# A change to a kernel

A Trainium2 kernel in raw Bass. Each change is traced through the code before it is run; then its result is given, and at the end why.

## The inputs

From the reference program:

~~~python
kernel_name = 'mk_sandwich_d2_jaxref_r8_45d5af'
~~~

The reference program's inputs, by name, type and shape:

~~~text
L0_attn_x: float32 [1, 2048, 256]
L0_attn_W_d_q: float32 [85, 256]
L0_attn_b_d_q: float32 [85]
L0_attn_q_norm_g: float32 [85]
L0_attn_q_norm_b: float32 [85]
L0_attn_W_u_q: float32 [256, 85]
L0_attn_b_u_q: float32 [256]
L0_attn_W_d_kv: float32 [136, 256]
L0_attn_b_d_kv: float32 [136]
L0_attn_kv_norm_g: float32 [128]
L0_attn_kv_norm_b: float32 [128]
L0_attn_W_u_kv: float32 [384, 128]
L0_attn_b_u_kv: float32 [384]
L0_attn_W_o: float32 [256, 256]
L0_attn_b_o: float32 [256]
L0_ffn_w_gate: int8 [256, 1024]
L0_ffn_w_up: int8 [256, 1024]
L0_ffn_w_down: int8 [1024, 256]
L0_ffn_s_gate: float32 [1024]
L0_ffn_s_up: float32 [1024]
L0_ffn_s_down: float32 [256]
L1_attn_w_qkv: float32 [768, 256]
L1_attn_b_qkv: float32 [768]
L1_attn_w_out: float32 [256, 256]
L1_attn_b_out: float32 [256]
L1_ffn_w_gate: int8 [256, 1024]
L1_ffn_w_up: int8 [256, 1024]
L1_ffn_w_down: int8 [1024, 256]
L1_ffn_s_gate: float32 [1024]
L1_ffn_s_up: float32 [1024]
L1_ffn_s_down: float32 [256]
~~~

## The kernel

This version passes the check below. Parts that the changes do not touch are left out, as marked.

~~~python
from contextlib import ExitStack
from collections import namedtuple
import numpy as np
import concourse.bass as bass
from concourse import mybir
ALU = mybir.AluOpType
ACT = mybir.ActivationFunctionType
AX = mybir.AxisListType
F32 = mybir.dt.float32
BF16 = mybir.dt.bfloat16
F16 = mybir.dt.float16
I8 = mybir.dt.int8
P = 128
T = 2048
C = 256
NT = T // P
KC = C // P
H = 16
DH = C // H
DQ = C // 3
DKV = C // 2
# ... lines 22 to 26 left out
CH = 512
NCH = T // CH
TPC = CH // P
HG = 4
NG = H // HG
Q_PARTS = (0, 0, 0, 1, 1, 2)
K_PARTS = (0, 1, 2, 0, 1, 0)
STACK_RUNS = ((0, 3), (3, 2), (5, 1))
HALF = 2
TH = T // HALF
CPH = NCH // HALF
NSTACK = DH * len(Q_PARTS)
NM = 3
KROWS = NSTACK + NM
VW = DH + 1
MASKED = -3.0e38
SCALE = 1.0 / DH ** 0.5
COLS = {"q_g": 0, "q_b": 1, "kv_g": 2, "kv_b": 3, "b_uq": 4, "b_uq_swap": 6, "b_kn": 8, "b_kr": 9,
        "b_qk1": 10, "s_gate": (14, 30), "s_up": (22, 38),
        "cos": 46, "sin": 48}
NCOLS = 50
ROWS = {"b_down": (0, DQ + DKV), "b_v": ((213, 256), (725, 256)), "b_o": ((469, 256), (981, 256)),
        "s_down": ((1237, 256), (1493, 256))}
NROWS = 1749
PB = 5
# ... lines 52 to 57 stand in the diff
def plan_attention():
    steps = STEP_ORDER
    n_steps = len(steps)
    s_units = [(n, h, r, c) for n, (_, Q) in enumerate(steps) for h in range(HG) for r in range(TPC)
               for c in range(Q + 1)]
    kts = [list(range(TPC * Q, TPC * Q + TPC)) + list(range(TPC * Q)) for _, Q in steps]
    t_list = [(n, i, kt, hp) for n in range(n_steps) for i, kt in enumerate(kts[n]) for hp in range(2)]
    pv_list = [(n, i, kt) for n in range(n_steps) for i, kt in enumerate(kts[n])]
    size = [sum(HG * (TPC * Q + r + 1) for r in range(TPC)) for _, Q in steps]
    upto = [sum(size[:n]) for n in range(n_steps + 1)] + [sum(size)]
    s_done = t_done = 0
    order = []
    pe = dve = act = pool = 0.0
    ring_free = [0.0] * RING
    m_parts, m_rows, evac, exp_end, t_end = {}, {}, {}, {}, {}
    pair_free = [0.0] * 2
    v_free = 0.0
# ... lines 75 to 81 stand in the diff
        if si < len(s_units) and s_units[si][0] < mt + 2:
            g = steps[s_units[si][0]][0]
            if g < 2 or g - 2 in t_end:
                n = t_list[ti][0] if ti < len(t_list) else n_steps - 1
                target = upto[n + 1] + (upto[n + 2] - upto[n + 1]) * (t_done - upto[n]) / size[n] + min(
                    LEAD, (upto[n_steps] - t_done) / LEAD_REST)
                cand.append((2 if s_done < target else 5, max(ring_free[ring % RING], t_end[g - 2] + LOAD_NS if g >= 2 else 0), "S"))
        if pi < len(pv_list) and pi in exp_end:
            n, i, kt = pv_list[pi]
            if i > 0 or n == 0 or n - 1 in evac:
# ... lines 92 to 98 stand in the diff
        pe = max(pe, ready)
        if kind == "S":
            n, h, r, c = s_units[si]
            g, Q = steps[n]
            width = CH if c < Q else P * (r + 1)
            pe += width / 2.4 + 6
            dve = max(dve, pe + PE_LAT) + width / 0.96 + DVE_NS
            ring_free[ring % RING] = dve + SEM_NS
            si += 1
            s_done += width // P
            last = si == len(s_units) or s_units[si][0] != n
            order.append(Step("S", n, g, Q, h=h, r=r, c=c, last=last, ring=ring))
            ring += 1
            if last:
                dve += 150
                pool = max(pool, dve + 100) + 900
                m_parts[n] = pool + 100
        elif kind == "MT":
            g, Q = steps[mt]
# ... lines 118 to 124 left out
        elif kind == "YT":
            g, Q = steps[yt]
# ... lines 127 to 132 left out
        elif kind == "T":
            n, i, kt, hp = t_list[ti]
            g, Q = steps[n]
            diag = kt >= TPC * Q
            off = P * (kt - TPC * Q) if diag else 0
# ... lines 138 to 141 left out
            last = i == len(kts[n]) - 1 and hp == 1
# ... lines 143 to 153 left out
        else:
            n, i, kt = pv_list[pi]
            g, Q = steps[n]
            diag = kt >= TPC * Q
            off = P * (kt - TPC * Q) if diag else 0
            sel_used += diag
            pe += 4 * (CH - off) / 2.4 * 1.08
            last = i == len(kts[n]) - 1
            order.append(Step("PV", n, g, Q, kt=kt, off=off, first=i == 0, last=last, j=pi,
                              sel=sel_used if diag else None))
# ... lines 164 to 168 left out
def build_program(nc, D, out):
    STEPS, ORDER = plan_attention()
    NSTEP = len(STEPS)
    RING_N = sum(1 for o in ORDER if o.ring is not None)
    T_N = sum(1 for o in ORDER if o.kind == "T")
    PV_N = sum(1 for o in ORDER if o.kind == "PV")
    SEL_N = max(o.sel for o in ORDER if o.kind == "PV" and o.sel is not None)
    MT_RING = {o.n: o.ring for o in ORDER if o.kind == "MT"}
    YT_RING = {o.n: o.ring for o in ORDER if o.kind == "YT"}
    LAST_T = {o.g: o.k for o in ORDER if o.kind == "T"}
    LAST_PV = {o.g: o.j for o in ORDER if o.kind == "PV"}
    with ExitStack() as ctx:
        def sb(name, shape, dt):
            return ctx.enter_context(nc.sbuf_tensor(name, shape, dt))
        def sem(name):
            return ctx.enter_context(nc.semaphore(name))
        X = sb("X", [P, NT, C], F32)
# ... lines 186 to 189 left out
        q_stack = sb("q_stack", [P, 2, HALF, HG, TH], BF16)
        k_stack = sb("k_stack", [P, 2, HALF, HG, TH], BF16)
# ... lines 192 to 196 left out
        ident = sb("ident", [P, P], F32)
        zeros = sb("zeros", [1, P], BF16)
        ident_bf = sb("ident_bf", [P, P], BF16)
        causal = sb("causal", [P, CH], F32)
        rem = sb("rem", [P, 2, CH], F32)
        parts = sb("parts", [P, PB, 3, CH], BF16)
        y_chunk = sb("y_chunk", [P, 2, CH], F32)
        m_tile = sb("m_tile", [P, 2, HG * TPC, NCH], F32)
        neg_max = sb("neg_max", [P, 2, HG * TPC], F32)
        m_rem = sb("m_rem", [P, 2, HG * TPC], F32)
        m_parts = sb("m_parts", [P, 2, P], BF16)
        m_rows = sb("m_rows", [NM * HG * TPC, 2, P], BF16)
        recip = sb("recip", [P, TPC, HG], F32)
# ... lines 210 to 214 left out
        ps = ctx.enter_context(nc.psum_tensor("ps", [P, 8, 512], F32))
        XT = region_a[:].rearrange("p (k t) -> p k t", k=KC)
        Y = region_a[:].rearrange("p (i c) -> p i c", i=NT)
        x16 = region_a[:].bitcast(F16).rearrange("p (s k t) -> p s k t", s=2, k=KC)
        V = region_v[:].rearrange("p (i c) -> p i c", i=NT)
        v_stage = region_vst[:].rearrange("p (b i h w) -> p b i h w", b=2, i=NT, h=HG)
        probs = region_p[:].rearrange("p (s h q) -> p s h q", s=SLOTS, h=HG)
# ... lines 222 to 244 left out
        psT = ps[:, 0:4, :].rearrange("p (b h) q -> p b h q", b=2)
        RING0, PV_BANK = 4, 7
# ... lines 247 to 267 left out
        SPLIT = ("u_ps", "hi", "rem", "mid", "lo", "v_ps", "v_sb")
        proj = [Sems("proj0", *SPLIT, "rot", "down_ps", "down_sb", "stat", "var", "std", "rstd", "z", "zt_ps", "zq_sb",
                     "zkv_sb"), Sems("proj1", *SPLIT)]
        parts_stored = [[sem(f"parts_stored{L}{b}") for b in range(PB)] for L in range(2)]
        stack_in = [[sem(f"stack{L}{b}") for b in range(2)] for L in range(2)]
        stack_half = [sem(f"stack_half{L}") for L in range(2)]
        s = Sems("att", "ring_filled", "ring_free", "negmax", "mparts", "t_filled", "exp_done", "selected",
                 "pv_done", "y_evac", "rcp", "v_staged", "v_ones")
        mrows_in = [sem(f"mrows_in{i}") for i in range(2)]
        MROWS_N = 16 * HG * (NSTEP // 2)
        oproj = [Sems(f"oproj{L}", "yt_ps", "yt_sb", "o_ps", "o_sb", "st") for L in range(2)]
        ffn = [Sems(f"ffn{L}", "gu_ps", "gate", "fuse", "rem", "lo", "down", "evac", "st") for L in range(2)]
        UNITS = [
            [(kind, 0, c) for c in range(NCH) for kind in ("kr", "q", "kn")] + [("q", 1, c) for c in range(NCH)],
            [("qk", m, c) for c in range(NCH) for m in (0, 2)] + [("qk", m, c) for c in range(NCH) for m in (1, 3)],
        ]
# ... lines 284 to 289 stand in the diff
            n = VU // (NU - EARLY[L])
            return range((u - EARLY[L]) * n, (u - EARLY[L] + 1) * n)
        def unit_dram(L, u):
            kind, m, c = UNITS[L][u]
            if kind == "qk":
                kind, m = ("q", m) if m < 2 else ("k", m - 2)
            half, ts = c // CPH, slice(c % CPH * CH, (c % CPH + 1) * CH)
            if kind in ("kn", "kr"):
                d = slice(0, DN) if kind == "kn" else slice(DN, DH)
                return D["k_parts0"][half, :, d, :, ts].rearrange("s d h t -> (d h) s t")
            return D["q_parts" if kind == "q" else "k_parts1"][m, half, :, :, :, ts].rearrange("s d h t -> (d h) s t")
        KPH = NT // HALF
# ... lines 302 to 307 left out
        def unit_bias(L, u):
            kind, m, c = UNITS[L][u]
            return {"kr": col("b_kr"), "q": col("b_uq", at=m), "kn": col("b_kn"), "qk": col("b_qk1", at=m)}[kind]
# ... lines 311 to 315 left out
        def q_at(o):
            return o.Q % CPH * CH
        block = ctx.enter_context(nc.Block())
        @block.sync
        def _(sp):
            xin = D["x"].rearrange("(i p) c -> p i c", p=P)
            for g in range(4):
                sp.dma_start(X[:, 4 * g:4 * g + 4, :], xin[:, 4 * g:4 * g + 4, :]).then_inc(x_in[g], 16)
            for L in range(2):
                def stack_dmas(g, halves=range(HALF)):
                    dmas = []
                    h0 = g % 2 * HG
                    for half in halves:
                        for first, n in STACK_RUNS:
                            rows_ = slice(first * DH, (first + n) * DH)
                            part = Q_PARTS[first]
                            src = D["q_parts"][g // 2, half, part:part + 1, :, h0:h0 + HG, :]
                            dmas.append((q_stack[rows_, g % 2, half, :, :].rearrange("p h t -> p (h t)"),
                                         src.rearrange("s d h t -> s d (h t)").broadcast_to([n, DH, HG * TH])))
                            src = (D["k_parts0"][half, 0:n, :, g * HG:(g + 1) * HG, :] if L == 0 else
# ... lines 336 to 357 left out
                for o in ORDER:
                    if o.kind == "MT":
                        sp.wait_ge(s.ring_free, L * RING_N + o.ring + 1)
                        for h in range(HG):
                            dst = q_stack[NSTACK:KROWS, o.g % 2, o.Q // CPH, h, q_at(o):q_at(o) + CH].rearrange(
                                "m (r t) -> m r t", r=TPC)
                            src = m_rows[h * NM * TPC:(h + 1) * NM * TPC, o.n % 2, :]
                            sp.dma_start(dst, src).then_inc(mrows_in[o.n % 2], 16)
                    if o.kind == "T" and o.k == LAST_T[o.g] and o.g + 2 < NG:
                        sp.wait_ge(s.t_filled, L * T_N + o.k + 1)
# ... lines 368 to 370 left out
            for g in range(4):
                sp.wait_ge(turn[4].added, 4 * g + 4)
                sp.dma_start(out.rearrange("(i p) c -> p i c", p=P)[:, 4 * g:4 * g + 4, :],
                             X[:, 4 * g:4 * g + 4, :]).then_inc(out_stored, 16)
            sp.wait_ge(out_stored, 64)
        @block.gpsimd
        def _(pool):
            def load_weights(L):
# ... lines 379 to 385 left out
                else:
                    pool.wait_ge(oproj[0].o_ps, NT // 2)
# ... lines 388 to 396 left out
            pool.dma_start(rows[:], D["rows"].broadcast_to([P, NROWS])).then_inc(rows_in, 16)
            pool.dma_start(rotary, D["rotary"].broadcast_to([P, 2 * C])).then_inc(rows_in, 16)
            load_weights(0)
            load_ffn(0)
            nc.gpsimd.memset(k_stack[NSTACK:KROWS, :, :, :, :], 1.0).then_inc(ones_done, 1)
            pool.wait_ge(ones_done, 1)
            def split_lo(L, u):
                pool.wait_ge(proj[L].mid, u + 1)
                nc.gpsimd.tensor_tensor(parts[:, u % PB, 2, :], rem[:, u % 2, :], parts[:, u % PB, 1, :],
                                        ALU.subtract).then_inc(proj[L].lo, 1)
            def add_residual(k, i):
                pool.wait_ge(turn[k].normed, i + 1)
                nc.gpsimd.tensor_tensor(X[:, i, :], X[:, i, :], A[:, i, :], ALU.add).then_inc(turn[k].added, 1)
            def stage_ones(L):
                nc.gpsimd.memset(v_stage[:, :, :, :, DH:VW], 1.0).then_inc(s.v_ones, 1)
            for L in range(2):
                if L == 0:
# ... lines 414 to 428 stand in the diff
                        mp = m_parts[:, o.n % 2, 0:NM * HG * TPC].rearrange("p (h s r) -> p s h r", s=NM, h=HG)
                        c0 = 4 * (L * NSTEP + o.n)
                        pool.wait_ge(s.negmax, L * NSTEP + o.n + 1)
                        if o.n >= 2:
                            pool.wait_ge(s.ring_filled, L * RING_N + MT_RING[o.n - 2] + 1)
                        nc.gpsimd.tensor_copy(mp[:, 0, :, :], nm).then_inc(s.mparts, 1)
                        pool.wait_ge(s.mparts, c0 + 1)
                        nc.gpsimd.tensor_tensor(mr, nm, mp[:, 0, :, :], ALU.subtract).then_inc(s.mparts, 1)
                        pool.wait_ge(s.mparts, c0 + 2)
# ... lines 438 to 443 stand in the diff
                        nc.gpsimd.affine_select(out=blk, in_=blk, compare_op=ALU.is_ge, fill=0.0, base=0,
                                                pattern=[[0, HG], [1, P]], channel_multiplier=-1
                                                ).then_inc(s.selected, 1)
                    if o.kind == "PV" and o.j == LAST_PV[o.g] and o.g + 2 < NG:
                        pool.wait_ge(s.pv_done, L * PV_N + o.j + 1)
                        stage_values(o.g + 2)
                for i in range(NT):
                    add_residual(1 + 2 * L, i)
                if L == 0:
                    load_weights(1)
                for u in range(NCH * NI):
                    c, i = divmod(u, NI)
                    pool.wait_ge(ffn[L].rem, u + 1)
# ... lines 457 to 468 left out
        def _(act):
# ... lines 470 to 477 left out
            def move_transposed(k, b):
                for u in range(2 * b, 2 * b + 2):
                    act.wait_ge(turn[k].tpose, u + 1)
                    src = ps[:, t_bank(k, u), :].rearrange("p (k t) -> p k t", k=KC)
                    if k % 2 == 0:
                        nc.scalar.copy(XT[:, :, u * 2 * P:(u + 1) * 2 * P], src).then_inc(turn[k].moved_a, 1)
                    else:
                        nc.scalar.copy(x16[:, 0, :, u * 2 * P:(u + 1) * 2 * P], src).then_inc(turn[k].moved_a, 1)
            def convert_ffn(L):
                act.wait_ge(wraw_in[L], 48)
                if L == 1:
                    act.wait_ge(ffn[0].down, NCH * NI)
                n = KC * INTER
                for k in range(3):
                    nc.scalar.copy(w_ffn[:, k * n:(k + 1) * n], w_raw[:, k * n:(k + 1) * n]).then_inc(wffn_done[L], 1)
            def split_hi(L, u):
# ... lines 494 to 500 stand in the diff
                nc.scalar.copy(parts[:, u % PB, 1, :], rem[:, u % 2, :]).then_inc(proj[L].mid, 1)
            act.dma_start(ident[:], D["ident"]).then_inc(ident_in, 16)
            act.dma_start(cols[:], D["cols"]).then_inc(consts_in, 16)
            act.dma_start(ident_bf[:], D["ident_bf"]).then_inc(consts_in, 16)
            act.dma_start(causal[:], D["causal"]).then_inc(consts_in, 16)
            act.wait_ge(setup_done, 4)
            act.wait_ge(consts_in, 48)
            for L in range(2):
                if L == 0:
                    for b in range(NCH):
# ... lines 511 to 513 left out
                else:
                    for b in range(NCH - 1):
                        move_transposed(2, b)
                    sqrt_residual(2, NCH - 1)
                move_transposed(2 * L, NCH - 1)
                def chunk_scalar(what, c):
# ... lines 520 to 524 left out
                    else:
                        act.wait_ge(p.zt_ps, c + 1)
                        nc.scalar.activation(cq_t[0:DQ, c * CH:(c + 1) * CH], ps[0:DQ, 6, :], ACT.Identity,
                                             scale=col("q_g", n=DQ), bias=col("q_b", n=DQ)).then_inc(p.zq_sb, 1)
# ... lines 529 to 536 left out
                for o in ORDER:
                    if o.kind == "T":
                        act.wait_ge(s.t_filled, L * T_N + o.k + 1)
                        if o.j >= SLOTS:
                            act.wait_ge(s.pv_done, L * PV_N + o.j - SLOTS + 1)
                        nc.scalar.activation(probs[:, o.j % SLOTS, 2 * o.hp:2 * o.hp + 2, o.off:CH],
                                             psT[:, o.k % 2, :, o.off:CH], ACT.Exp, scale=SCALE).then_inc(s.exp_done, 1)
                    if o.kind == "PV" and o.last:
                        act.wait_ge(s.pv_done, L * PV_N + o.j + 1)
# ... lines 546 to 588 left out
        def _(dve):
# ... lines 590 to 598 left out
            def normalize_branch(k, b):
# ... lines 600 to 602 left out
                nc.vector.reciprocal(rstd[:, bs, 0], std[:, bs, 0]).then_inc(tn.rstd_done, 1)
                dve.wait_ge(tn.rstd_done, b + 1)
                for i in range(TPC * b, TPC * (b + 1)):
                    nc.vector.tensor_scalar(A[:, i, :], A[:, i, :], mv[:, i, 0, 0:1], rstd[:, i, 0:1], ALU.subtract,
                                            ALU.mult).then_inc(tn.normed, 1)
            def stats_residual(k, b):
                if k == 0:
                    dve.wait_ge(x_in[b], 16)
                stats_of(X, b, 1, turn[k].var2, turn[k].stats2, turn[k].added if k > 0 else None)
            def normalize_residual(k, b):
# ... lines 613 to 615 left out
                nc.vector.reciprocal(rstd[:, bs, 1], std[:, bs, 1]).then_inc(tn.rstd2, 1)
                dve.wait_ge(tn.rstd2, b + 1)
                for i in range(TPC * b, TPC * (b + 1)):
                    nc.vector.tensor_scalar(A[:, i, :], X[:, i, :], mv[:, i, 1, 0:1], rstd[:, i, 1:2], ALU.subtract,
                                            ALU.mult).then_inc(tn.xhat, 1)
            def low_parts(k, b):
                for u in range(2 * b, 2 * b + 2):
                    dve.wait_ge(turn[k].moved_a, u + 1)
                    sl = slice(u * 2 * P, (u + 1) * 2 * P)
                    nc.vector.tensor_tensor(x16[:, 1, :, sl], ps[:, t_bank(k, u), :].rearrange("p (k t) -> p k t", k=KC),
                                            x16[:, 0, :, sl], ALU.subtract).then_inc(turn[k].moved_v, 1)
            def unit_rem(L, u):
                p = proj[L]
# ... lines 629 to 642 stand in the diff
            nc.vector.memset(ps[:, PV_BANK, :], 0.0).then_inc(setup_done, 1)
            for L in range(2):
                p = proj[L]
                if L == 0:
                    for b in range(NCH):
                        stats_residual(0, b)
                        if b > 0:
                            normalize_residual(0, b - 1)
                else:
                    normalize_residual(2, NCH - 2)
                    normalize_branch(2, NCH - 1)
                    stats_residual(2, NCH - 1)
                normalize_residual(2 * L, NCH - 1)
                if L == 0:
# ... lines 657 to 659 left out
                    for a, r in ((w_uq, rotary[0:DQ, 0:C]), (w_uq_swap, rotary[0:DQ, C:2 * C])):
                        nc.vector.tensor_tensor(a, a, r, ALU.mult).then_inc(p.rot, 1)
                    for a, name in (("b_uq", "cos"), ("b_uq_swap", "sin")):
                        nc.vector.tensor_tensor(col(a, 2), col(a, 2), col(name, 2), ALU.mult).then_inc(p.rot, 1)
                    dve.wait_ge(p.rot, 4)
                    nc.vector.tensor_tensor(w_uq, w_uq, w_uq_swap, ALU.add).then_inc(p.rot, 1)
# ... lines 666 to 668 left out
                    dve.wait_ge(turn[0].tpose, NT // 2)
                    halves = tuple(enumerate((slice(0, DQ), slice(DQ, DQ + DKV))))
                    def chunk_down(c):
                        first, end = TPC * c, TPC * (c + 1)
                        for i in range(first, end + 2):
                            if i < end:
                                dve.wait_ge(p.down_ps, i + 1)
                                nc.vector.tensor_tensor(c_down[:, i, :], ps[:, 4 + i % 2, 0:DQ + DKV], row("b_down"),
                                                        ALU.add).then_inc(p.down_sb, 1)
                            if first <= i - 1 < end:
                                dve.wait_ge(p.down_sb, i)
# ... lines 680 to 685 left out
                    def chunk_z(c):
                        bs = slice(TPC * c, TPC * (c + 1))
                        dve.wait_ge(p.std, c + 1)
                        nc.vector.reciprocal(rstd[:, bs, :], std[:, bs, :]).then_inc(p.rstd, 1)
                        dve.wait_ge(p.rstd, c + 1)
                        for i in range(TPC * c, TPC * (c + 1)):
                            for w, cs in halves:
                                nc.vector.tensor_scalar(c_down[:, i, cs], c_down[:, i, cs], mv[:, i, w, 0:1],
                                                        rstd[:, i, w:w + 1], ALU.subtract, ALU.mult).then_inc(p.z, 1)
                    def chunk_ckv(c):
                        dve.wait_ge(p.zt_ps, c + 1)
                        nc.vector.tensor_scalar(ckv_t[:, c * CH:(c + 1) * CH], ps[:, 7, :], col("kv_g"),
                                                col("kv_b"), ALU.mult, ALU.add).then_inc(p.zkv_sb, 1)
                    chunk = {"down": chunk_down, "z": chunk_z, "c": chunk_ckv}
                for u in range(NU):
# ... lines 701 to 745 stand in the diff
                    for i in range(TPC * b, TPC * (b + 1)):
                        if i % 2 == 0:
                            dve.wait_ge(q.o_ps, i // 2 + 1)
                        nc.vector.tensor_tensor(A[:, i, :], ps[:, 2 + i // 2 % 2, i % 2 * C:(i % 2 + 1) * C],
                                                row("b_o", L), ALU.add).then_inc(q.o_sb, 1)
                    stats_of(A, b, 0, q.st, turn[k1].stats_done, q.o_sb)
                o_value(0)
                o_value(1)
                normalize_branch(k1, 0)
# ... lines 755 to 763 left out
                def down_out(c):
                    dve.wait_ge(f.down, NI * (c + 1))
                    for t in range(TPC):
                        i = TPC * c + t
                        nc.vector.tensor_tensor(A[:, i, :], ps[:, 4 + t // 2, t % 2 * C:(t % 2 + 1) * C], row("s_down", L),
                                                ALU.mult).then_inc(f.evac, 1)
                    stats_of(A, c, 0, f.st, turn[2 + 2 * L].stats_done, f.evac)
                for u in range(NCH * NI):
# ... lines 772 to 775 left out
                    nc.vector.scalar_tensor_tensor(fuse_r[:, u % 3, :], ps[:, 2 + u % 2, :], col("s_up", layer=L, at=i),
                                                   gate_r[:, u % 2, :], ALU.mult, ALU.mult).then_inc(f.fuse, 1)
                    dve.wait_ge(f.fuse, u + 1)
                    nc.vector.tensor_tensor(frem_r[:, u % 3, :], fuse_r[:, u % 3, :], fuse_hi[:, u % 3, :],
                                            ALU.subtract).then_inc(f.rem, 1)
# ... lines 781 to 794 left out
                down_out(NCH - 1)
            normalize_branch(4, NCH - 1)
        @block.tensor
        def _(pe):
            def transpose_batch(k, b):
                for u in range(2 * b, 2 * b + 2):
                    if k % 2 == 1 and u >= 2:
                        pe.wait_ge(turn[k].moved_v, u - 1)
                    for t in range(2):
                        i = 2 * u + t
                        pe.wait_ge(turn[k].xhat, i + 1)
                        for kc in range(KC):
                            ins = pe.transpose(ps[:, t_bank(k, u), kc * 2 * P + t * P:kc * 2 * P + (t + 1) * P],
                                               A[:, i, kc * P:(kc + 1) * P], ident[:])
                    ins.then_inc(turn[k].tpose, 1)
            def mm(o, a, b, first, last):
                return pe.matmul(o, a, b, start=first, stop=last)
# ... lines 812 to 821 stand in the diff
                elif kind == "q":
                    pe.wait_ge(p.zq_sb, c + 1)
                    pe.wait_ge(p.rot, 6)
                    ins = mm(ps[:, b, :], w_uq[:, m * P:(m + 1) * P], cq_t[0:DQ, cs], True, True)
                elif kind == "kn":
                    pe.wait_ge(p.zkv_sb, c + 1)
                    ins = mm(ps[:, b, :], w_kn, ckv_t[:, cs], True, True)
                else:
# ... lines 830 to 835 stand in the diff
                    pe.wait_ge(p.zkv_sb, NCH)
                if v >= 2:
# ... lines 838 to 844 stand in the diff
                        ins = mm(o, ckv_t[:, ts], w_v0, True, True)
                    else:
                        for kc in range(KC):
                            ins = mm(o, XT[:, kc, ts], w_qkv[:, kc, 2 * C:3 * C], kc == 0, kc == KC - 1)
                ins.then_inc(p.v_ps, 1)
            pe.wait_ge(ident_in, 16)
            pe.wait_ge(setup_done, 4)
            for L in range(2):
                p = proj[L]
                for b in range(NCH - L):
                    transpose_batch(2 * L, b)
                pe.wait_ge(w_in[L], 16 * (7 if L == 0 else 2))
                if L == 0:
                    pe.wait_ge(turn[0].moved_a, NT // 2)
                def chunk_tensor(what, c):
                    p = proj[0]
                    for i in range(TPC * c, TPC * (c + 1)):
                        if what == "down":
                            if i >= 2:
                                pe.wait_ge(p.down_sb, i - 1)
                            for kc in range(KC):
                                ins = mm(ps[:, 4 + i % 2, 0:DQ + DKV], XT[:, kc, i * P:(i + 1) * P], w_down[:, kc, :],
                                         kc == 0, kc == KC - 1)
                            ins.then_inc(p.down_ps, 1)
                        else:
                            if i == TPC * c and c > 0:
                                pe.wait_ge(p.zq_sb, c)
                                pe.wait_ge(p.zkv_sb, c)
                            t = i - TPC * c
                            pe.wait_ge(p.z, 2 * i + 2)
                            pe.transpose(ps[0:DQ, 6, t * P:(t + 1) * P], c_down[:, i, 0:DQ], ident[:])
                            ins = pe.transpose(ps[:, 7, t * P:(t + 1) * P], c_down[:, i, DQ:DQ + DKV], ident[:])
                    if what == "zt":
                        ins.then_inc(p.zt_ps, 1)
# ... lines 879 to 891 stand in the diff
                    pe.wait_ge(consts_in, 48)
# ... lines 893 to 951 stand in the diff
                def o_transpose(u):
                    if u >= 2:
                        pe.wait_ge(q.yt_sb, u - 1)
                    for t in range(2):
                        for kc in range(KC):
                            ins = pe.transpose(ps[:, u % 2, (2 * t + kc) * P:(2 * t + kc + 1) * P],
                                               Y[:, 2 * u + t, kc * P:(kc + 1) * P], ident[:])
                    ins.then_inc(q.yt_ps, 1)
                o_transpose(0)
                for u in range(NT // 2):
                    if u + 1 < NT // 2:
# ... lines 963 to 966 left out
                    for t in range(2):
                        for kc in range(KC):
                            ins = mm(ps[:, 2 + u % 2, t * C:(t + 1) * C], y_t[:, u % 2, 2 * t + kc, :], w_o[:, kc, :],
                                     kc == 0, kc == KC - 1)
                    ins.then_inc(q.o_ps, 1)
# ... lines 972 to 975 left out
                def down(u):
# ... lines 977 to 983 left out
                    for t in range(TPC):
                        for k, part in enumerate((fuse_hi, frem_hi, flo_r)):
                            ins = mm(ps[:, 4 + t // 2, t % 2 * C:(t % 2 + 1) * C], part[:, u % 3, t * P:(t + 1) * P],
                                     w_dn[:, i, :], False, i == NI - 1 and k == 2 and t % 2 == 1)
                    ins.then_inc(f.down, 1)
                for u in range(NCH * NI):
# ... lines 990 to 994 left out
                    for w, bank in ((w_gate, u % 2), (w_up, 2 + u % 2)):
                        for kc in range(KC):
                            for k in range(2):
                                ins = mm(ps[:, bank, :], w[:, kc, i * P:(i + 1) * P],
# ... lines 999 to 1008 left out
def kernel(**inputs):
# ... lines 1010 to 1035 left out
    for L in range(2):
# ... lines 1037 to 1059 left out
    D = {k: nc.dram_tensor(f"in_{k}", v.shape, mybir.dt.from_np(v.dtype), kind="ExternalInput").ap()
         for k, v in arrays.items()}
    for name, shape in (("q_parts", (2, HALF, 3, DH, H // 2, TH)), ("k_parts0", (HALF, 3, DH, H, TH)),
                        ("k_parts1", (2, HALF, 3, DH, H // 2, TH))):
        D[name] = nc.dram_tensor(name, shape, BF16, kind="Internal").ap()
# ... lines 1065 to 1068 left out
~~~

## The check

Each version is built for the chip and then run in the instruction-level simulator with its race detector on. The run must end, and the outputs must be finite and agree with the reference within bounds. A version can fail by a data race, a semaphore race, a deadlock, NaN or inf, wrong values, a read of memory that it has not written, or a refusal by the build. The simulator fills memory that was never written with NaN and refuses most reads of bytes that still belong to an earlier tile.

## Change 1, to the kernel above

~~~diff
--- before.py
+++ after.py
@@ -52,6 +52,7 @@
 RING = 3
 SLOTS = 3
 PE_LAT, SEM_NS, DVE_NS, LOAD_NS = 160, 80, 70, 20000
+EARLY_S = 32
 STEP_ORDER = [(g, Q) for g in range(NG) for Q in (range(NCH) if g % 2 == 0 else reversed(range(NCH)))]
 LEAD, LEAD_REST = 280, 3
 Step = namedtuple("Step", "kind n g Q h r c kt off first last hp ring k j sel", defaults=(None,) * 14)
@@ -75,7 +76,7 @@
     ring = k = si = mt = yt = ti = pi = sel = sel_used = 0
     while yt < n_steps:
         cand = []
-        if mt < n_steps and mt in m_parts:
+        if mt < n_steps and mt in m_parts and si >= EARLY_S:
             cand.append((0, max(m_parts[mt], ring_free[ring % RING]), "MT"))
         if yt in evac:
             cand.append((1, max(evac[yt], ring_free[ring % RING]), "YT"))
@@ -92,7 +93,7 @@
                 cand.append((4.5, max(exp_end[pi], v_free if i == 0 else 0), "PV"))
         if ti < len(t_list):
             n, i, kt, hp = t_list[ti]
-            if n in m_rows and ti // 2 < pi + SLOTS:
+            if n in m_rows and ti // 2 < pi + SLOTS and si >= EARLY_S:
                 cand.append((4, max(m_rows[n], pair_free[k % 2]), "T"))
         ready_now = [x for x in cand if x[1] <= pe + 1]
         _, ready, kind = min(ready_now) if ready_now else min(cand, key=lambda x: (x[1], x[0]))
@@ -284,6 +285,9 @@
         NU = 16
         VU = NT // 2
         EARLY = (12, 8)
+        def scores_after(L, u):
+            n = EARLY_S // (NU - EARLY[L])
+            return ORDER[(u - EARLY[L]) * n:(u - EARLY[L] + 1) * n] if u >= EARLY[L] else []
         def v_after(L, u):
             if u < EARLY[L]:
                 return range(0)
@@ -414,15 +418,10 @@
                     stage_ones(0)
                 for u in range(NU):
                     split_lo(L, u)
-                pool.wait_ge(proj[L].v_sb, VU)
-                if L == 1:
-                    stage_ones(1)
                 def stage_values(g):
                     nc.gpsimd.tensor_copy(v_stage[:, g % 2, :, :, 0:DH],
                                           V[:, :, g * HG * DH:(g + 1) * HG * DH].rearrange("p i (h d) -> p i h d", h=HG)
                                           ).then_inc(s.v_staged, 1)
-                stage_values(0)
-                stage_values(1)
                 for o in ORDER:
                     if o.kind == "S" and o.last:
                         nm, mr = (m[:, o.n % 2, :].rearrange("p (h r) -> p h r", h=HG) for m in (neg_max, m_rem))
@@ -438,6 +437,12 @@
                         nc.gpsimd.tensor_copy(mp[:, 1, :, :], mr).then_inc(s.mparts, 1)
                         pool.wait_ge(s.mparts, c0 + 3)
                         nc.gpsimd.tensor_tensor(mp[:, 2, :, :], mr, mp[:, 1, :, :], ALU.subtract).then_inc(s.mparts, 1)
+                        if o.n == 0:
+                            pool.wait_ge(proj[L].v_sb, VU)
+                            if L == 1:
+                                stage_ones(1)
+                            stage_values(0)
+                            stage_values(1)
                     if o.kind == "T" and o.first and o.hp == 1:
                         pool.wait_ge(s.exp_done, L * T_N + o.k + 1)
                         blk = probs[:, o.j % SLOTS, :, o.off:o.off + P]
@@ -494,7 +499,7 @@
                 act.wait_ge(proj[L].u_ps, u + 1)
                 if u >= PB:
                     act.wait_ge(parts_stored[L][u % PB], 16 * (u // PB))
-                nc.scalar.activation(parts[:, u % PB, 0, :], ps[:, u % 4, :], ACT.Identity,
+                nc.scalar.activation(parts[:, u % PB, 0, :], ps[:, u % 3, :], ACT.Identity,
                                      bias=unit_bias(L, u)).then_inc(proj[L].hi, 1)
             def split_mid(L, u):
                 act.wait_ge(proj[L].rem, u + 1)
@@ -629,14 +634,52 @@
                 dve.wait_ge(p.hi, u + 1)
                 if u >= 2:
                     dve.wait_ge(p.lo, u - 1)
-                nc.vector.scalar_tensor_tensor(rem[:, u % 2, :], ps[:, u % 4, :], unit_bias(L, u), parts[:, u % PB, 0, :],
+                nc.vector.scalar_tensor_tensor(rem[:, u % 2, :], ps[:, u % 3, :], unit_bias(L, u), parts[:, u % PB, 0, :],
                                                ALU.add, ALU.subtract).then_inc(p.rem, 1)
             def v_value(L, v):
                 dve.wait_ge(proj[L].v_ps, v + 1)
                 for t in range(2):
-                    ins = nc.vector.tensor_tensor(V[:, 2 * v + t, :], ps[:, 6 + v % 2, t * C:(t + 1) * C],
+                    ins = nc.vector.tensor_tensor(V[:, 2 * v + t, :], ps[:, (3, 7)[v % 2], t * C:(t + 1) * C],
                                                   row("b_v", L), ALU.add)
                 ins.then_inc(proj[L].v_sb, 1)
+            def attend(L, orders):
+                base = L * RING_N
+                for o in orders:
+                    if o.kind == "S":
+                        n = CH if o.c < o.Q else P * (o.r + 1)
+                        if o.h == o.r == o.c == 0 and o.n >= 2:
+                            dve.wait_ge(s.negmax, L * NSTEP + o.n - 1)
+                        dve.wait_ge(s.ring_filled, base + o.ring + 1)
+                        scores = ps[:, RING0 + o.ring % RING, 0:n]
+                        maximum = m_tile[:, o.n % 2, o.h * TPC + o.r, o.c:o.c + 1]
+                        if o.c < o.Q:
+                            nc.vector.tensor_reduce(maximum, scores, AX.X, ALU.max).then_inc(s.ring_free, 1)
+                        else:
+                            nc.vector.tensor_tensor_reduce(scores, scores, causal[:, CH - n:CH], 1.0, MASKED, ALU.add,
+                                                           ALU.max, maximum).then_inc(s.ring_free, 1)
+                        if o.last:
+                            dve.wait_ge(s.ring_free, base + o.ring + 1)
+                            if o.n >= 2:
+                                dve.wait_ge(s.mparts, 4 * (L * NSTEP + o.n - 1))
+                            nc.vector.tensor_reduce(neg_max[:, o.n % 2, :], m_tile[:, o.n % 2, :, 0:o.Q + 1], AX.X,
+                                                    ALU.max, negate=True).then_inc(s.negmax, 1)
+                    if o.kind == "MT":
+                        dve.wait_ge(s.ring_filled, base + o.ring + 1)
+                        if o.n >= 2:
+                            dve.wait_ge(mrows_in[o.n % 2], L * MROWS_N + 16 * HG * (o.n // 2))
+                        src = ps[0:NM * HG * TPC, RING0 + o.ring % RING, 0:P // 2].bitcast(BF16)
+                        nc.vector.tensor_copy(m_rows[:, o.n % 2, :], src).then_inc(s.ring_free, 1)
+                    if o.kind == "YT":
+                        dve.wait_ge(s.ring_filled, base + o.ring + 1)
+                        y4 = ps[:, RING0 + o.ring % RING, :].rearrange("p (r h w) -> p r h w", r=TPC, h=HG)
+                        if o.n >= 1:
+                            dve.wait_ge(s.ring_free, base + YT_RING[o.n - 1] + 1)
+                        nc.vector.reciprocal(recip[:], y4[:, :, :, DH]).then_inc(s.rcp, 1)
+                        dve.wait_ge(s.rcp, L * NSTEP + o.n + 1)
+                        dst = Y[:, TPC * o.Q:TPC * (o.Q + 1), o.g * HG * DH:(o.g + 1) * HG * DH]
+                        nc.vector.tensor_tensor(dst.rearrange("p r (h d) -> p r h d", h=HG), y4[:, :, :, 0:DH],
+                                                recip[:].rearrange("p r (h o) -> p r h o", o=1)
+                                                .broadcast_to([P, TPC, HG, DH]), ALU.mult).then_inc(s.ring_free, 1)
             nc.vector.memset(m_parts[:], 0.0).then_inc(setup_done, 1)
             nc.vector.memset(eps[:], EPS).then_inc(setup_done, 1)
             nc.vector.memset(zeros[:], 0.0).then_inc(setup_done, 1)
@@ -701,45 +744,10 @@
                     for what, c in before(L, DVE_BEFORE, u):
                         chunk[what](c)
                     unit_rem(L, u)
+                    attend(L, scores_after(L, u))
                     for v in v_after(L, u):
                         v_value(L, v)
-                base = L * RING_N
-                for o in ORDER:
-                    if o.kind == "S":
-                        n = CH if o.c < o.Q else P * (o.r + 1)
-                        if o.h == o.r == o.c == 0 and o.n >= 2:
-                            dve.wait_ge(s.negmax, L * NSTEP + o.n - 1)
-                        dve.wait_ge(s.ring_filled, base + o.ring + 1)
-                        scores = ps[:, RING0 + o.ring % RING, 0:n]
-                        maximum = m_tile[:, o.n % 2, o.h * TPC + o.r, o.c:o.c + 1]
-                        if o.c < o.Q:
-                            nc.vector.tensor_reduce(maximum, scores, AX.X, ALU.max).then_inc(s.ring_free, 1)
-                        else:
-                            nc.vector.tensor_tensor_reduce(scores, scores, causal[:, CH - n:CH], 1.0, MASKED, ALU.add,
-                                                           ALU.max, maximum).then_inc(s.ring_free, 1)
-                        if o.last:
-                            dve.wait_ge(s.ring_free, base + o.ring + 1)
-                            if o.n >= 2:
-                                dve.wait_ge(s.mparts, 4 * (L * NSTEP + o.n - 1))
-                            nc.vector.tensor_reduce(neg_max[:, o.n % 2, :], m_tile[:, o.n % 2, :, 0:o.Q + 1], AX.X,
-                                                    ALU.max, negate=True).then_inc(s.negmax, 1)
-                    if o.kind == "MT":
-                        dve.wait_ge(s.ring_filled, base + o.ring + 1)
-                        if o.n >= 2:
-                            dve.wait_ge(mrows_in[o.n % 2], L * MROWS_N + 16 * HG * (o.n // 2))
-                        src = ps[0:NM * HG * TPC, RING0 + o.ring % RING, 0:P // 2].bitcast(BF16)
-                        nc.vector.tensor_copy(m_rows[:, o.n % 2, :], src).then_inc(s.ring_free, 1)
-                    if o.kind == "YT":
-                        dve.wait_ge(s.ring_filled, base + o.ring + 1)
-                        y4 = ps[:, RING0 + o.ring % RING, :].rearrange("p (r h w) -> p r h w", r=TPC, h=HG)
-                        if o.n >= 1:
-                            dve.wait_ge(s.ring_free, base + YT_RING[o.n - 1] + 1)
-                        nc.vector.reciprocal(recip[:], y4[:, :, :, DH]).then_inc(s.rcp, 1)
-                        dve.wait_ge(s.rcp, L * NSTEP + o.n + 1)
-                        dst = Y[:, TPC * o.Q:TPC * (o.Q + 1), o.g * HG * DH:(o.g + 1) * HG * DH]
-                        nc.vector.tensor_tensor(dst.rearrange("p r (h d) -> p r h d", h=HG), y4[:, :, :, 0:DH],
-                                                recip[:].rearrange("p r (h o) -> p r h o", o=1)
-                                                .broadcast_to([P, TPC, HG, DH]), ALU.mult).then_inc(s.ring_free, 1)
+                attend(L, ORDER[EARLY_S:])
                 q = oproj[L]
                 k1, k2 = 1 + 2 * L, 2 + 2 * L
                 def o_value(b):
@@ -812,10 +820,10 @@
             def unit_products(L, u):
                 p = proj[L]
                 kind, m, c = UNITS[L][u]
-                b = u % 4
+                b = u % 3
                 cs = slice(c * CH, (c + 1) * CH)
-                if u >= 4:
-                    pe.wait_ge(p.rem, u - 3)
+                if u >= 3:
+                    pe.wait_ge(p.rem, u - 2)
                 if kind == "kr":
                     for kc in range(KC):
                         ins = mm(ps[:, b, :], w_kr[:, kc, :], XT[:, kc, cs], kc == 0, kc == KC - 1)
@@ -830,6 +838,59 @@
                     for kc in range(KC):
                         ins = mm(ps[:, b, :], w_qkv[:, kc, m * P:(m + 1) * P], XT[:, kc, cs], kc == 0, kc == KC - 1)
                 ins.then_inc(p.u_ps, 1)
+            seen = set()
+            stepped = set()
+            n_half = 16 * 2 * len(STACK_RUNS)
+            def attend(L, orders):
+                for o in orders:
+                    if o.ring is not None and o.ring >= RING:
+                        pe.wait_ge(s.ring_free, L * RING_N + o.ring - RING + 1)
+                    if o.kind == "S":
+                        if (L, o.g) not in seen and (o.g > 0 or o.Q >= NCH // 2):
+                            seen.add((L, o.g))
+                            pe.wait_ge(stack_in[L][o.g % 2], n_half * (HALF * (o.g // 2 + 1) - (o.g % 2 == 0)))
+                        n = CH if o.c < o.Q else P * (o.r + 1)
+                        bank = ps[:, RING0 + o.ring % RING, :]
+                        ins = mm(bank[:, 0:n], q_stack[0:NSTACK, o.g % 2, o.Q // CPH, o.h, q_at(o) + o.r * P:q_at(o) + (o.r + 1) * P],
+                                 k_stack[0:NSTACK, o.g % 2, o.c // CPH, o.h, o.c % CPH * CH:o.c % CPH * CH + n], True, True)
+                        ins.then_inc(s.ring_filled, 1)
+                    if o.kind == "MT":
+                        pe.wait_ge(s.mparts, 4 * (L * NSTEP + o.n + 1))
+                        pe.transpose(ps[:, RING0 + o.ring % RING, 0:P // 2].bitcast(BF16),
+                                     m_parts[:, o.n % 2, :], ident_bf[:]).then_inc(s.ring_filled, 1)
+                    if o.kind == "T":
+                        if (L, o.n) not in stepped:
+                            stepped.add((L, o.n))
+                            pe.wait_ge(mrows_in[o.n % 2], L * MROWS_N + 16 * HG * (o.n // 2 + 1))
+                        if o.k >= 2:
+                            pe.wait_ge(s.exp_done, L * T_N + o.k - 1)
+                        for h in range(2):
+                            hh = 2 * o.hp + h
+                            ins = mm(psT[:, o.k % 2, h, o.off:CH],
+                                     k_stack[0:KROWS, o.g % 2, o.kt // KPH, hh, o.kt % KPH * P:(o.kt % KPH + 1) * P],
+                                     q_stack[0:KROWS, o.g % 2, o.Q // CPH, hh, q_at(o) + o.off:q_at(o) + CH], True, True)
+                        ins.then_inc(s.t_filled, 1)
+                    if o.kind == "PV":
+                        if o.sel is not None:
+                            pe.wait_ge(s.selected, L * SEL_N + o.sel)
+                        else:
+                            pe.wait_ge(s.exp_done, L * T_N + 2 * o.j + 2)
+                        if o.first:
+                            pe.wait_ge(s.v_staged, L * NG + o.g + 1)
+                            if o.n == 0:
+                                pe.wait_ge(s.v_ones, L + 1)
+                            if o.n > 0:
+                                pe.wait_ge(s.y_evac, L * NSTEP + o.n)
+                        for h in range(HG):
+                            ins = mm(ps[32 * h:32 * h + VW, PV_BANK, o.off:CH], v_stage[:, o.g % 2, o.kt, h, :],
+                                     probs[:, o.j % SLOTS, h, o.off:CH], o.first, o.last)
+                        ins.then_inc(s.pv_done, 1)
+                    if o.kind == "YT":
+                        pe.wait_ge(s.y_evac, L * NSTEP + o.n + 1)
+                        for r in range(TPC):
+                            ins = pe.transpose(ps[:, RING0 + o.ring % RING, r * P:(r + 1) * P],
+                                               y_chunk[:, o.n % 2, r * P:(r + 1) * P], ident[:])
+                        ins.then_inc(s.ring_filled, 1)
             def v_products(L, v):
                 p = proj[L]
                 if L == 0 and v == 0:
@@ -838,7 +899,7 @@
                     pe.wait_ge(p.v_sb, v - 1)
                 for t in range(2):
                     ts = slice((2 * v + t) * P, (2 * v + t + 1) * P)
-                    o = ps[:, 6 + v % 2, t * C:(t + 1) * C]
+                    o = ps[:, (3, 7)[v % 2], t * C:(t + 1) * C]
                     if L == 0:
                         if v < 2:
                             pe.wait_ge(p.zq_sb, NCH)
@@ -879,13 +940,19 @@
                 for u in range(NU):
                     for what, c in before(L, PE_BEFORE, u):
                         chunk_tensor(what, c)
-                    if L == 1 and u in (0, 2, 4):
+                    if L == 1 and u in (0, 2, 3):
                         pe.wait_ge(turn[2].moved_a, 4 if u == 0 else 2 * (u // 2 + 1))
-                        if u == 4:
+                        if u == 3:
                             pe.wait_ge(f.evac, NT)
                             transpose_batch(2, NCH - 1)
                             pe.wait_ge(turn[2].moved_a, NT // 2)
                     unit_products(L, u)
+                    if u == EARLY[L]:
+                        if L == 0:
+                            pe.wait_ge(p.down_sb, NT)
+                            pe.wait_ge(p.zq_sb, NCH)
+                        pe.wait_ge(stack_half[L], n_half)
+                    attend(L, scores_after(L, u))
                     for v in v_after(L, u):
                         v_products(L, v)
                 if L == 0:
@@ -893,59 +960,7 @@
                     pe.wait_ge(ones_done, 1)
                 pe.wait_ge(p.rem, NU)
                 pe.wait_ge(p.v_sb, VU)
-                seen = set()
-                n_half = 16 * 2 * len(STACK_RUNS)
-                pe.wait_ge(stack_half[L], n_half)
-                stepped = set()
-                for o in ORDER:
-                    if o.ring is not None and o.ring >= RING:
-                        pe.wait_ge(s.ring_free, L * RING_N + o.ring - RING + 1)
-                    if o.kind == "S":
-                        if o.g not in seen and (o.g > 0 or o.Q >= NCH // 2):
-                            seen.add(o.g)
-                            pe.wait_ge(stack_in[L][o.g % 2], n_half * (HALF * (o.g // 2 + 1) - (o.g % 2 == 0)))
-                        n = CH if o.c < o.Q else P * (o.r + 1)
-                        bank = ps[:, RING0 + o.ring % RING, :]
-                        ins = mm(bank[:, 0:n], q_stack[0:NSTACK, o.g % 2, o.Q // CPH, o.h, q_at(o) + o.r * P:q_at(o) + (o.r + 1) * P],
-                                 k_stack[0:NSTACK, o.g % 2, o.c // CPH, o.h, o.c % CPH * CH:o.c % CPH * CH + n], True, True)
-                        ins.then_inc(s.ring_filled, 1)
-                    if o.kind == "MT":
-                        pe.wait_ge(s.mparts, 4 * (L * NSTEP + o.n + 1))
-                        pe.transpose(ps[:, RING0 + o.ring % RING, 0:P // 2].bitcast(BF16),
-                                     m_parts[:, o.n % 2, :], ident_bf[:]).then_inc(s.ring_filled, 1)
-                    if o.kind == "T":
-                        if o.n not in stepped:
-                            stepped.add(o.n)
-                            pe.wait_ge(mrows_in[o.n % 2], L * MROWS_N + 16 * HG * (o.n // 2 + 1))
-                        if o.k >= 2:
-                            pe.wait_ge(s.exp_done, L * T_N + o.k - 1)
-                        for h in range(2):
-                            hh = 2 * o.hp + h
-                            ins = mm(psT[:, o.k % 2, h, o.off:CH],
-                                     k_stack[0:KROWS, o.g % 2, o.kt // KPH, hh, o.kt % KPH * P:(o.kt % KPH + 1) * P],
-                                     q_stack[0:KROWS, o.g % 2, o.Q // CPH, hh, q_at(o) + o.off:q_at(o) + CH], True, True)
-                        ins.then_inc(s.t_filled, 1)
-                    if o.kind == "PV":
-                        if o.sel is not None:
-                            pe.wait_ge(s.selected, L * SEL_N + o.sel)
-                        else:
-                            pe.wait_ge(s.exp_done, L * T_N + 2 * o.j + 2)
-                        if o.first:
-                            pe.wait_ge(s.v_staged, L * NG + o.g + 1)
-                            if o.n == 0:
-                                pe.wait_ge(s.v_ones, L + 1)
-                            if o.n > 0:
-                                pe.wait_ge(s.y_evac, L * NSTEP + o.n)
-                        for h in range(HG):
-                            ins = mm(ps[32 * h:32 * h + VW, PV_BANK, o.off:CH], v_stage[:, o.g % 2, o.kt, h, :],
-                                     probs[:, o.j % SLOTS, h, o.off:CH], o.first, o.last)
-                        ins.then_inc(s.pv_done, 1)
-                    if o.kind == "YT":
-                        pe.wait_ge(s.y_evac, L * NSTEP + o.n + 1)
-                        for r in range(TPC):
-                            ins = pe.transpose(ps[:, RING0 + o.ring % RING, r * P:(r + 1) * P],
-                                               y_chunk[:, o.n % 2, r * P:(r + 1) * P], ident[:])
-                        ins.then_inc(s.ring_filled, 1)
+                attend(L, ORDER[EARLY_S:])
                 pe.wait_ge(s.ring_free, (L + 1) * RING_N)
                 pe.wait_ge(s.exp_done, (L + 1) * T_N)
                 q = oproj[L]
~~~

### Trace

1. Hunks in order.
 - `EARLY_S = 32`; the planner withholds MT and T until `si >= EARLY_S`.
 - `scores_after(L, u)` slices the first 32 entries of ORDER over units `u >= EARLY[L]`.
 - Pool: the `v_sb` wait, `stage_ones(1)` and `stage_values(0/1)` move after the mparts work of step 0.
 - ACT and DVE: projection banks change from `u % 4` to `u % 3`; V banks change from 6, 7 to 3, 7.
 - DVE: `attend` becomes a function, called inside the unit loop and again with `ORDER[EARLY_S:]`.
 - PE: the same banks, `if u >= 3: pe.wait_ge(p.rem, u - 2)`, `attend`, sets keyed by L, the late transpose batch at u == 3 rather than 4, and new waits at `u == EARLY[L]`.

2. Are the first 32 entries all of kind S? MT and T are barred until si = 32. PV needs `exp_end` and YT needs `evac`, which come from T and PV. With mt = 0 the S guard admits steps 0 and 1: 4·4·1 = 16 and 4·4·2 = 32 units, so 48 are available. Entries 0-15 are step 0 and 16-31 are half of step 1. For L=0 n = 32/4 = 8: u=12 takes 0-7, u=15 takes 24-31. For L=1 n = 4: u=8 takes 0-3, u=15 takes 28-31. PE and DVE use the same slices and both finish with `ORDER[32:]`, so nothing is dropped or repeated.

3. Projection banks, now 0, 1, 2. Unit 3 writes bank 0 after `p.rem >= 1`, which is unit 0's DVE read; that read itself followed `p.hi`, the ACT read. Unit 12 waits for rem 10 (unit 9, bank 0), and unit 15 for rem 13 (unit 12). Each reuse is covered for both readers, and the two readers are ordered by `dve.wait_ge(p.hi, u + 1)`.

4. V banks 3 and 7. Bank 3 is no longer a projection bank. At L=0 its transposes were consumed before `pe.wait_ge(turn[0].moved_a, NT // 2)` passed. Bank 7 held the zt transposes, and `pe.wait_ge(p.zkv_sb, NCH)` precedes v = 0. At L=1 `moved_a, NT // 2` passed at u = 3, before the first V product at u = 8. For v >= 2 the wait `v_sb, v - 1` gives the right two-deep reuse: v = 2 needs v = 0 read out, v = 7 needs v = 5.

5. Score ring, banks 4, 5, 6, now written during projection. At L=0 the down products use banks 4 and 5 and zt uses 6. The added `pe.wait_ge(p.down_sb, NT)` and `pe.wait_ge(p.zq_sb, NCH)` follow the last reads of these banks. V has left bank 6, so interleaved S and V do not meet: S in 4-6, V in 3 and 7, units in 0-2. At L=1 `f.evac, NT` covers FFN banks 4 and 5, and `moved_a, NT // 2` covers the transposes; both stand before u = 8. The L=0 ring was drained by `ring_free, (L + 1) * RING_N`.

6. Why does the L=1 transpose batch move to u = 3? ACT runs `move_transposed(2, NCH - 1)` before any `split_hi`. Unit 3 now needs rem 1, which needs hi 1, which comes after that move, which needs the last batch. With the batch left at u = 4 this would be a cycle. At u = 3 the wait is `2 * (3 // 2 + 1)` = 4, then evac, batch and `moved_a` 8, all before `unit_products(1, 3)`. Units 0-2 need no rem. The cycle is avoided. Chunk 1 units (u = 2, 3) need XT through moved 4 and later ones through 8, which holds.

7. Can the wait on `stack_half` close a cycle? Group 0, half 0 needs chunks 0 and 1: units 0-5 at L=0 (kr, q, kn) and units 0-3 at L=1. PE has issued unit 12, or unit 8, before waiting. ACT, DVE and Pool can carry the needed units through without unit 13 or 9: `unit_rem(12)` needs only lo of units 0-10. The SP lines that place the half-stack loads among the stores are left out. A load placed behind the store of a unit after 12 (or 8) would hang, but no printed line says so.

8. Is half 0 enough for entries 0-31? They have g = 0 and Q = 0 or 1, so `o.Q // CPH` = 0, and c <= 1 gives k half 0. Count: 16·2·3 = 96, as before. Entries with Q >= 2 still wait on `stack_in`. S reads only rows `0:NSTACK`, so the `ones_done` wait may stay later, before T. `seen` and `stepped` now outlive a layer, but their keys hold L, so layer 1 waits again.

9. DVE and PE interleaving. Per unit PE does product, S slice, V; DVE does rem, S slice, V, in matching order. At u = 12, S ring 3 on PE waits for `ring_free` 1; DVE issues it after `unit_rem(12)`, whose inputs do not need PE to go further. PE unit 13 needs rem 11, already passed on DVE. No cycle arises there. `causal` is read earlier on DVE now; ACT waited `consts_in, 48` before any hi, and DVE waits on hi, so the bytes have landed.

10. PE's waits before `ORDER[32:]` remain: `p.rem, NU` and `p.v_sb, VU`. T writes banks 0-3 and PV writes bank 7 only from there, after the unit and V reads. MT's `consts_in` wait also stays in front.

11. Pool. Step 0's last S is entry 15; its negmax comes in DVE's u = 13 (L=0) or u = 11 (L=1). Pool first ends all `split_lo`, computes mparts 1-4, then waits `v_sb, VU`, which needs nothing more from Pool. MT of step 0 needs mparts 4, already given. At L=1 `stage_ones` and `stage_values` still follow `v_sb` of that layer, which PE and DVE reach after the earlier layer's PV. `v_staged` still counts 4 per layer with group order 0, 1, 2, 3, and PV waits for it and for `v_ones`.

12. Small buffers at L=1: neg_max, m_tile and m_parts slots 0 and 1 were last used in L=0, whose MTs were evacuated by DVE before `oproj`. DVE's early writes come after that on its own path, and Pool's m_parts write follows `negmax`. Y aliases XT, but Y is written only at YT, beyond the `v_sb` wait. Suspicion closed.

13. Weighing: the riskiest new access is S in banks 4-6 beside projection; `down_sb`, `zq_sb`, `f.evac` and `moved_a` close it. The remaining doubt is the left-out SP order behind `stack_half`, where a late load would mean a hang. The printed lines hold together, so a pass is forecast.

Verdict before the run: it passes the check (chance of passing: 80 in 100).

### Result

The version passed the check.

## Why change 1 passed

A near version deadlocked:

~~~text
DeadlockException: Deadlock detected!
simulate(): machine quiescent with 38 timeline(s) still parked — deadlock:
  core 0 I-12724: parked on SemWait { wait: SyncWait { sync_type: semaphore, id: 188, ant_name: Some("proj1_rem"), wait_mode: sem_ge_imm, wait_value: Some(1), wait_reg: None }, receive_overhead_ns: 29 }
  core 0 I-235: parked on SemWait { wait: SyncWait { sync_type: semaphore, id: 190, ant_name: Some("proj1_lo"), wait_mode: sem_ge_imm, wait_value: Some(1), wait_reg: None }, receive_overhead_ns: 0 }
[cut]
~~~

From that version to this one:

~~~diff
--- before.py
+++ after.py
@@ -941,7 +941,7 @@
                     for what, c in before(L, PE_BEFORE, u):
                         chunk_tensor(what, c)
-                    if L == 1 and u in (0, 2, 4):
+                    if L == 1 and u in (0, 2, 3):
                         pe.wait_ge(turn[2].moved_a, 4 if u == 0 else 2 * (u // 2 + 1))
-                        if u == 4:
+                        if u == 3:
                             pe.wait_ge(f.evac, NT)
                             transpose_batch(2, NCH - 1)
~~~

The change could most easily have broken on the layer 1 order of the last transpose batch. With three projection banks, `if u >= 3: pe.wait_ge(p.rem, u - 2)` makes PE wait for `proj1_rem` 1 at unit 3. That needs unit 0's `proj1_hi`. ACT calls `move_transposed(2 * L, NCH - 1)`, which waits for the `tpose` counts of that batch, apparently ahead of its first `split_hi`; the calling lines are left out. So the batch must be issued before unit 3's wait. `if u == 3:` does this, because `transpose_batch(2, NCH - 1)` stands ahead of `unit_products(L, u)`.

In the near version the batch stood at `u == 4`, so PE stopped at unit 3 first. The message shows `proj1_rem` awaited at 1, matching that wait, and `proj1_lo` at 1, an increment that follows rem and mid. It prints no engine names; I-12724 is likely PE.

In the kernel before the change, `if u >= 4: pe.wait_ge(p.rem, u - 3)` first waited at unit 4, after the batch issued in the same trip, so `u == 4` was safe. The deciding rule is the code's: each engine meets its waits in stream order, and the streams of PE, ACT and DVE (which increments `proj1_rem`) closed a cycle.

On a chip. No chip run of this version is shown, and a pass in the simulator leaves that open.

The trace in hindsight. Step 6 decided it: it named the cycle through `split_hi`, rem 1 and the last batch, and the near version's run shows it. Recounts agree: unit 3 waits for rem 1, `2 * (3 // 2 + 1)` is 4, the first 32 entries are all S out of 48 available, and the half-stack count is 96. Step 7 rested on left-out SP lines and said so; the pass settles in the simulator that no late load hangs. Step 6's ACT order also rests partly on left-out lines, as do the transpose banks in steps 4 and 5, since `t_bank` is not printed.

To carry over. When a rotation of PSUM banks shrinks, find the first trip that now waits for a bank, and check that work placed at a fixed trip number, on which that wait depends through other engines, is issued before it.
